# A change to a kernel

A Trainium2 kernel in raw Bass. Each change is traced through the code before it is run; then its result is given, and at the end why.

## The inputs

From the reference program:

~~~python
kernel_name = 'mk_cond_resid_d2_seqx_r2_609f6d'
_drawn_inputs = setup_inputs
def setup_inputs(seed: int=0):
    np.random.seed(seed)
    _w = jnp.asarray
    def _rec_inputs():
        import jax
        import jax.numpy as jnp
        _rk = jax.random.key(seed)
        x = -0.000125 + 0.9999 * jax.random.normal(jax.random.fold_in(_rk, 1), (2, 2048, 512), jnp.float32)
        _lenS = 2048 - jax.random.randint(jax.random.fold_in(_rk, 7), (2,), 0, max(1, 2048 // 4) + 1, jnp.int32)
        _lenS2 = 2048 - jax.random.randint(jax.random.fold_in(_rk, 8), (2,), 0, max(1, 2048 // 4) + 1, jnp.int32)
        cond_1024 = -0.00493535 + 1.00056 * jax.random.normal(jax.random.fold_in(_rk, 11), (2, 512), jnp.float32)
        return (x, cond_1024)
    x, cond_1024 = _rec_inputs()
    def _L0_cond_setup():
        import jax, jax.numpy as jnp
        import numpy as np
        N, T, D, H = (64, 256, 512, 512)
        key = jax.random.key(seed)
        k1, k2, k3, k4 = jax.random.split(key, 4)
        x = jax.random.normal(k1, (N, T, D), dtype=jnp.float32)
        h0 = jax.random.normal(k2, (N, H), dtype=jnp.float32)
        Wx = jax.random.normal(k3, (D, H), dtype=jnp.float32) / np.sqrt(D)
        Wh = jax.random.normal(k4, (H, H), dtype=jnp.float32) / np.sqrt(H)
        b = jnp.zeros((H,), dtype=jnp.float32)
        return {'x': x, 'h0': h0, 'Wx': Wx, 'Wh': Wh, 'b': b}
    _L0_cond_all = _L0_cond_setup()
    _L0_cond_in = {k: v for k, v in _L0_cond_all.items() if k in ('Wx', 'Wh', 'b')}
    del _L0_cond_all
    def _L1_cond_setup():
        import jax, jax.numpy as jnp
        import numpy as np
        N, T, D, H = (64, 256, 512, 512)
        key = jax.random.key(seed)
        k1, k2, k3, k4 = jax.random.split(key, 4)
        x = jax.random.normal(k1, (N, T, D), dtype=jnp.float32)
        h0 = jax.random.normal(k2, (N, H), dtype=jnp.float32)
        Wx = jax.random.normal(k3, (D, H), dtype=jnp.float32) / np.sqrt(D)
        Wh = jax.random.normal(k4, (H, H), dtype=jnp.float32) / np.sqrt(H)
        b = jnp.zeros((H,), dtype=jnp.float32)
        return {'x': x, 'h0': h0, 'Wx': Wx, 'Wh': Wh, 'b': b}
    _L1_cond_all = _L1_cond_setup()
    _L1_cond_in = {k: v for k, v in _L1_cond_all.items() if k in ('Wx', 'Wh', 'b')}
    del _L1_cond_all
    return {'x': x, 'cond_1024': cond_1024, 'L0_cond_Wx': _L0_cond_in['Wx'], 'L0_cond_Wh': _L0_cond_in['Wh'], 'L0_cond_b': _L0_cond_in['b'], 'L1_cond_Wx': _L1_cond_in['Wx'], 'L1_cond_Wh': _L1_cond_in['Wh'], 'L1_cond_b': _L1_cond_in['b']}
def setup_inputs(seed=0):
    import zlib
    import numpy as np
    out = dict(_drawn_inputs(seed))
    spreads = {'L0_cond_b': (0.0, 0.1), 'L1_cond_b': (0.0, 0.1)}
    factors = {'cond_1024': 3.199}
    for name, (base, spread) in spreads.items():
        noise = np.random.default_rng([zlib.crc32(name.encode()), seed]).standard_normal(out[name].shape)
        drawn = base * np.exp(spread * noise) if base else spread * noise
        out[name] = jnp.asarray(drawn.astype(out[name].dtype))
    for name, factor in factors.items():
        out[name] = (out[name] * factor).astype(out[name].dtype)
    return out
~~~

## The kernel

This version passes the check below.

~~~python
import concourse.bass as bass
from concourse import mybir
from contextlib import ExitStack
def residual_rnn_pair(nc, x_t, cond_t, wx0, wh0, b0, wx1, wh1, b1, out_t):
    fp32 = mybir.dt.float32
    fp16 = mybir.dt.float16
    ALU = mybir.AluOpType
    ACT = mybir.ActivationFunctionType
    AX = mybir.AxisListType
    P = 128
    D = wx0.shape[0]
    M = D // P
    B = cond_t.shape[1] // M
    U = 16
    CW = M * U * B
    C = x_t.shape[1] // CW
    S = 2
    HI, LO = 0, 1
    NW = 32
    H = 2
    V = 8
    PARTS = (slice(0, 12), slice(12, U))
    BANK = 512
    GROUP = U * S * B
    MH = M // H
    L = (0, 1)
    WSCALE = 4096.0
    BPARTS = 3
    STORES = [32, 32, 32, 16, 8, 4, 2, 1, 1]
    assert sum(STORES) == C
    B_STEPS = 3 * BPARTS - 1
    W_BLOCKS = [(kind, k) for kind in ("x", "h") for k in range(M)]
    assert len(W_BLOCKS) + BPARTS < U
    wx, wh, bias = (wx0, wx1), (wh0, wh1), (b0, b1)
    with ExitStack() as ctx:
        def sb(name, shape, dt):
            return ctx.enter_context(nc.sbuf_tensor(name, shape, dt))
        def sem(name):
            return ctx.enter_context(nc.semaphore(name))
        def per_layer(make, name, *args):
            return [make(f"{name}{l}", *args) for l in L]
        X = sb("X", [P, C * CW], fp32)
        cond = sb("cond", [P, M * B], fp32)
        w_f32 = {(kind, l): sb(f"w_f32_{kind}{l}", [P, M, D], fp32) for l in L for kind in ("x", "h")}
        w_part = {(kind, l): sb(f"w_part_{kind}{l}", [P, M, S, D], fp16) for l in L for kind in ("x", "h")}
        b_f32 = per_layer(sb, "b_f32_", [P, P], fp32)
        b_rest = per_layer(sb, "b_rest_", [P, P], fp32)
        b_tmp = per_layer(sb, "b_tmp_", [P, P], fp16)
        b_part = per_layer(sb, "b_part_", [P, P], fp16)
        b_select = sb("b_select", [P, M, U, B], fp16)
        x_part = per_layer(sb, "x_part_", [P, M, U, S, B], fp16)
        h_wide = per_layer(sb, "h_wide_", [P, M, NW], fp16)
        h_part = [h[:, :, 0:S * B].rearrange("p m (s b) -> p m s b", s=S) for h in h_wide]
        h_chunk = per_layer(sb, "h_chunk_", [P, M, U, B], fp32)
        z_sum = per_layer(sb, "z_sum_", [P, M, B], fp32)
        banks = ctx.enter_context(nc.psum_tensor("banks", [P, (H + 1) * len(L) * BANK], fp32))
        def z_bank(l, h):
            return (l * (H + 1) + H * h) * BANK
        def xw_bank(l):
            return (l * (H + 1) + 1) * BANK
        def xw_at(l, m):
            return xw_bank(l) + m * GROUP
        def z_terms(l, h, u):
            first, second = sorted((z_bank(l, h), xw_at(l, h * MH) + u * S * B))
            return bass.AP(banks, first, [[(H + 1) * len(L) * BANK, P], [GROUP, MH], [1, B],
                                         [second - first, 2], [B, S]])
        cond_loaded = sem("cond_loaded")
        x_first_loaded = sem("x_first_loaded")
        x_rest_loaded = sem("x_rest_loaded")
        b_loaded = per_layer(sem, "b_loaded_")
        wx_loaded = [[sem(f"wx_loaded_{l}_{h}") for h in range(H)] for l in L]
        wh_loaded = [[sem(f"wh_loaded_{l}_{h}") for h in range(H)] for l in L]
        zeroed = sem("zeroed")
        select_step = sem("select_step")
        wx_hi = per_layer(sem, "wx_hi_")
        wh_hi = per_layer(sem, "wh_hi_")
        wx_ready = per_layer(sem, "wx_ready_")
        wh_ready = per_layer(sem, "wh_ready_")
        b_step = sem("b_step")
        h0_hi = sem("h0_hi")
        x_hi = per_layer(sem, "x_hi_")
        x_ready = per_layer(sem, "x_ready_")
        proj_done = per_layer(sem, "proj_done_")
        z_ready = [[sem(f"z_ready_{l}_{h}") for h in range(H)] for l in L]
        sum_ready = [[sem(f"sum_ready_{l}_{h}") for h in range(H)] for l in L]
        tanh_done = [[sem(f"tanh_done_{l}_{h}") for h in range(H)] for l in L]
        h_ready = [[sem(f"h_ready_{l}_{h}") for h in range(H)] for l in L]
        h_used = [[sem(f"h_used_{l}_{part}") for part in range(len(PARTS))] for l in L]
        pool_waited = sem("pool_waited")
        stored = sem("stored")
        def half(h):
            return slice(h * MH, (h + 1) * MH)
        def steps_done(turn, u):
            return turn * U + (u + 1)
        def chunks_done(c):
            return (c + 1) * U
        def used(l, c, part):
            return (c + 1 + l) * U + (PARTS[part].start + 1)
        block = ctx.enter_context(nc.Block())
        FIRST = 2 * CW
        @block.sync
        def _(sp):
            def load_weights(kind, l, w, loaded):
                for h in range(H):
                    sp.dma_start(w_f32[kind, l][:, half(h), :],
                                 w[l].rearrange("(k p) n -> p k n", p=P)[:, half(h), :]).then_inc(loaded[l][h], 16)
            def load_bias(l):
                for part in range(BPARTS):
                    sp.dma_start(b_f32[l][32 * part:32 * part + M, :],
                                 bias[l].rearrange("(m p) -> m p", p=P)).then_inc(b_loaded[l], 16)
            load_weights("x", 0, wx, wx_loaded)
            sp.dma_start(X[:, 0:FIRST], x_t[:, 0:FIRST]).then_inc(x_first_loaded, 16)
            sp.wait_ge(zeroed, 1)
            load_bias(0)
            sp.dma_start(cond[:, :], cond_t).then_inc(cond_loaded, 16)
            load_weights("h", 0, wh, wh_loaded)
            load_bias(1)
            load_weights("x", 1, wx, wx_loaded)
            load_weights("h", 1, wh, wh_loaded)
            sp.dma_start(X[:, FIRST:], x_t[:, FIRST:]).then_inc(x_rest_loaded, 16)
            c = 0
            for n in STORES:
                sp.wait_ge(h_used[1][-1], used(1, c + n - 1, len(PARTS) - 1))
                sp.dma_start(out_t[:, c * CW:(c + n) * CW], X[:, c * CW:(c + n) * CW]).then_inc(stored, 16)
                c += n
            sp.wait_ge(stored, 16 * len(STORES))
        @block.gpsimd
        def _(pool):
            nc.gpsimd.memset(b_select[:, :, :, :], 0.0).then_inc(select_step, 1)
            for part in range(BPARTS):
                pool.wait_ge(select_step, part + 1)
                nc.gpsimd.affine_select(out=b_select[:, :, :, :], in_=b_select[:, :, :, :], compare_op=ALU.not_equal,
                                        fill=WSCALE, base=-32 * part, pattern=[[-1, M], [0, U], [0, B]],
                                        channel_multiplier=1).then_inc(select_step, 1)
            def chunk(c):
                return X[:, bass.ds(c * CW, CW)].rearrange("p (m u b) -> p m u b", m=M, u=U)
            def wait_apart(what, value):
                pool.wait_ge(what, value)
                pool.sem_inc(pool_waited, 1)
            def split_x0(c):
                nc.gpsimd.tensor_copy(x_part[0][:, :, :, HI, :], chunk(c)).then_inc(x_hi[0], 1)
                wait_apart(x_hi[0], c + 1)
                nc.gpsimd.tensor_tensor(x_part[0][:, :, :, LO, :], chunk(c), x_part[0][:, :, :, HI, :],
                                        ALU.subtract).then_inc(x_ready[0], U)
            def add_states(l, c, part):
                now = PARTS[part]
                nc.gpsimd.tensor_tensor(chunk(c)[:, :, now, :], chunk(c)[:, :, now, :], h_chunk[l][:, :, now, :],
                                        ALU.add).then_inc(h_used[l][part], U)
            def split_x1(c, part):
                now = PARTS[part]
                wait_apart(tanh_done[0][-1], steps_done(c, now.stop - 1))
                nc.gpsimd.tensor_tensor(x_part[1][:, :, now, HI, :], chunk(c)[:, :, now, :], h_chunk[0][:, :, now, :],
                                        ALU.add).then_inc(x_hi[1], 1)
                add_states(0, c, part)
                wait_apart(h_used[0][part], used(0, c, part))
                wait_apart(x_hi[1], c * len(PARTS) + part + 1)
                nc.gpsimd.tensor_tensor(x_part[1][:, :, now, LO, :], chunk(c)[:, :, now, :], x_part[1][:, :, now, HI, :],
                                        ALU.subtract).then_inc(x_ready[1], now.stop - now.start)
            def turn(c, split0=True, layer0=True, layer1=True):
                if split0:
                    wait_apart(proj_done[0], c + 1)
                    split_x0(c + 1)
                if layer0:
                    if not isinstance(c, int) or c >= 1:
                        wait_apart(proj_done[1], c)
                    for part in range(len(PARTS)):
                        split_x1(c, part)
                if layer1:
                    for part, now in enumerate(PARTS):
                        wait_apart(tanh_done[1][-1], steps_done(c, now.stop - 1))
                        add_states(1, c - 1, part)
            for l in L:
                for part in range(len(PARTS)):
                    pool.sem_inc(h_used[l][part], used(l, -1, part))
            for h in range(H):
                pool.sem_inc(z_ready[1][h], U)
                pool.sem_inc(sum_ready[1][h], U)
                pool.sem_inc(tanh_done[1][h], U)
            pool.wait_ge(x_first_loaded, 16)
            split_x0(0)
            pool.wait_ge(cond_loaded, 16)
            pool.wait_ge(zeroed, 1)
            start = cond[:, :].rearrange("p (m b) -> p m b", m=M)
            for l in L:
                nc.gpsimd.tensor_copy(h_part[l][:, :, HI, :], start).then_inc(h0_hi, 1)
            for l in L:
                pool.wait_ge(h0_hi, l + 1)
                for h in range(H):
                    nc.gpsimd.tensor_tensor(h_part[l][:, half(h), LO, :], start[:, half(h), :],
                                            h_part[l][:, half(h), HI, :], ALU.subtract).then_inc(h_ready[l][h], l * U + 1)
            turn(0, layer1=False)
            pool.wait_ge(x_rest_loaded, 16)
            with pool.Fori(1, C - 1) as c:
                turn(c)
            turn(C - 1, split0=False)
            pool.sem_inc(x_ready[0], U)
            turn(C, split0=False, layer0=False)
        @block.scalar
        def _(act):
            def convert_weights(l, kind, k):
                loaded, done = (wx_loaded, wx_hi) if kind == "x" else (wh_loaded, wh_hi)
                if k % MH == 0:
                    act.wait_ge(loaded[l][k // MH], 16)
                nc.scalar.activation(w_part[kind, l][:, k, HI, :], w_f32[kind, l][:, k, :], ACT.Copy,
                                     scale=WSCALE).then_inc(done[l], 1)
            for kind, k in W_BLOCKS:
                convert_weights(0, kind, k)
            def step(l, turn, u):
                for part, now in enumerate(PARTS):
                    if u == now.start:
                        act.wait_ge(h_used[l][part], steps_done(turn, u))
                for h in range(H):
                    act.wait_ge(sum_ready[l][h], steps_done(turn, u))
                    nc.scalar.activation(h_part[l][:, half(h), HI, :], z_sum[l][:, half(h), :], ACT.Tanh,
                                         scale=1.0 / WSCALE)
                    nc.scalar.activation(h_chunk[l][:, half(h), u, :], z_sum[l][:, half(h), :], ACT.Tanh,
                                         scale=1.0 / WSCALE).then_inc(tanh_done[l][h], 1)
            for u in range(U):
                step(0, 0, u)
                if u < len(W_BLOCKS):
                    convert_weights(1, *W_BLOCKS[u])
            with act.Fori(1, C) as c:
                for u in range(U):
                    step(0, c, u)
                    step(1, c, u)
            for u in range(U):
                step(1, C, u)
        @block.vector
        def _(dve):
            for l in L:
                nc.vector.memset(b_f32[l][:, :], 0.0)
                nc.vector.memset(b_part[l][:, :], 0.0)
                last = nc.vector.memset(h_wide[l][:, :, :], 0.0)
            last.then_inc(zeroed, 1)
            def split_bias(l, part):
                step = l * B_STEPS + 3 * part
                if part == 0:
                    dve.wait_ge(b_loaded[l], 16 * BPARTS)
                rest = b_rest[l] if part else b_f32[l]
                if part:
                    dve.wait_ge(b_step, step)
                nc.vector.tensor_copy(b_tmp[l][:, :], rest[:, :]).then_inc(b_step, 1)
                dve.wait_ge(b_step, step + 1)
                rows = slice(32 * part, 32 * part + M)
                nc.vector.tensor_copy(b_part[l][rows, :], b_tmp[l][rows, :]).then_inc(b_step, 1)
                if part < BPARTS - 1:
                    nc.vector.tensor_tensor(b_rest[l][:, :], rest[:, :], b_tmp[l][:, :],
                                            ALU.subtract).then_inc(b_step, 1)
            def split_weights(l, kind, k):
                hi, done = (wx_hi, wx_ready) if kind == "x" else (wh_hi, wh_ready)
                dve.wait_ge(hi[l], k + 1)
                nc.vector.scalar_tensor_tensor(
                    out=w_part[kind, l][:, k, LO, :], in0=w_f32[kind, l][:, k, :], scalar=WSCALE,
                    in1=w_part[kind, l][:, k, HI, :], op0=ALU.mult, op1=ALU.subtract).then_inc(done[l], 1)
            for kind, k in W_BLOCKS[:M]:
                split_weights(0, kind, k)
            for part in range(BPARTS):
                split_bias(0, part)
            for kind, k in W_BLOCKS[M:]:
                split_weights(0, kind, k)
            def split_layer1(u):
                if 1 <= u <= len(W_BLOCKS):
                    split_weights(1, *W_BLOCKS[u - 1])
                if 0 < u - len(W_BLOCKS) <= BPARTS:
                    split_bias(1, u - len(W_BLOCKS) - 1)
            registers = [dve.alloc_register(f"due_{n}") for n in range(2)]
            def count(turn, u):
                if isinstance(turn, int):
                    return steps_done(turn, u)
                dve.reg_mov(registers[u % 2], steps_done(turn, u))
                return dve.snap(registers[u % 2])
            def steps(layers, turn, behind=None):
                due = count(turn, 0)
                for u in range(U):
                    now = due
                    for l in layers:
                        for h in range(H):
                            dve.wait_ge(z_ready[l][h], now)
                            nc.vector.tensor_reduce(z_sum[l][:, half(h), :], z_terms(l, h, u), AX.XY,
                                                    ALU.add).then_inc(sum_ready[l][h], 1)
                        if l == layers[-1] and u + 1 < U:
                            due = count(turn, u + 1)
                        for h in range(H):
                            dve.wait_ge(tanh_done[l][h], now)
                            nc.vector.tensor_tensor(h_part[l][:, half(h), LO, :], h_chunk[l][:, half(h), u, :],
                                                    h_part[l][:, half(h), HI, :],
                                                    ALU.subtract).then_inc(h_ready[l][h], 1)
                    if behind:
                        behind(u)
            steps((0,), 0, behind=split_layer1)
            with dve.Fori(1, C) as c:
                steps(L, c)
            steps((1,), C)
        @block.tensor
        def _(pe):
            def project(l):
                into = banks[:, xw_bank(l):xw_bank(l) + M * GROUP]
                last = nc.tensor.matmul(into.rearrange("p (m u s b) -> p m u s b", m=M, u=U, s=S)[:, :, :, HI, :],
                                        b_part[l][:, :], b_select[:, :, :, :],
                                        start=True, stop=False, skip_group_check=True)
                for m in range(M):
                    for k in range(M):
                        for w in range(S):
                            last = nc.tensor.matmul(
                                banks[:, xw_at(l, m):xw_at(l, m) + GROUP],
                                w_part["x", l][:, k, w, m * P:(m + 1) * P],
                                x_part[l][:, k, :, :, :].rearrange("p u s b -> p (u s b)"),
                                start=False, stop=(m, k, w) == (M - 1, M - 1, S - 1), skip_group_check=True)
                last.then_inc(proj_done[l], 1)
            def step(l, n):
                for hk in range(H):
                    pe.wait_ge(h_ready[l][hk], n + 1)
                    for h in range(H):
                        for m in range(MH):
                            at = z_bank(l, h) + m * GROUP
                            for k in range(hk * MH, (hk + 1) * MH):
                                for w in range(S):
                                    last = nc.tensor.matmul(
                                        banks[:, at:at + NW],
                                        w_part["h", l][:, k, w, (h * MH + m) * P:(h * MH + m + 1) * P],
                                        h_wide[l][:, k, :], start=(hk, m, k, w) == (0, 0, 0, 0),
                                        stop=(hk, m, k, w) == (H - 1, MH - 1, M - 1, S - 1), skip_group_check=True)
                        if hk == H - 1:
                            last.then_inc(z_ready[l][h], 1)
            pe.wait_ge(select_step, 1 + BPARTS)
            pe.wait_ge(b_step, B_STEPS)
            pe.wait_ge(wx_ready[0], M)
            pe.wait_ge(x_ready[0], chunks_done(0))
            project(0)
            pe.wait_ge(wh_ready[0], M)
            for t in range(U):
                step(0, t)
            pe.wait_ge(x_ready[0], chunks_done(1))
            pe.wait_ge(sum_ready[0][-1], U)
            project(0)
            pe.wait_ge(b_step, 2 * B_STEPS)
            pe.wait_ge(wx_ready[1], M)
            pe.wait_ge(wh_ready[1], M)
            end = pe.alloc_register("end")
            with nc.Fori(1, C, engines=(mybir.EngineType.PE,)) as c:
                begin = pe.snap(c * U)
                pe.wait_ge(x_ready[1], chunks_done(c - 1))
                pe.wait_ge(sum_ready[1][-1], begin)
                project(1)
                pe.reg_mov(end, begin + U)
                with nc.Fori(begin, end, V, engines=(mybir.EngineType.PE,)) as n:
                    for v in range(V):
                        step(0, n + v)
                        step(1, n + v)
                pe.wait_ge(x_ready[0], chunks_done(c + 1))
                pe.wait_ge(sum_ready[0][-1], begin + U)
                project(0)
            pe.wait_ge(x_ready[1], chunks_done(C - 1))
            pe.wait_ge(sum_ready[1][-1], C * U)
            project(1)
            for u in range(U):
                step(1, C * U + u)
def kernel(x, cond_1024, L0_cond_Wx, L0_cond_Wh, L0_cond_b, L1_cond_Wx, L1_cond_Wh, L1_cond_b):
    import numpy as np
    import concourse.bacc as bacc
    from concourse.bass_utils import run_bass_kernel_spmd
    P, U = 128, 16
    x, cond = np.asarray(x), np.asarray(cond_1024)
    B, T, D = x.shape
    M, C = D // P, T // U
    x_t = x.reshape(B, C, U, M, P).transpose(4, 1, 3, 2, 0).reshape(P, -1)
    cond_t = cond.reshape(B, M, P).transpose(2, 1, 0).reshape(P, -1)
    arrays = {"x_t": x_t, "cond_t": cond_t, "wx0": L0_cond_Wx, "wh0": L0_cond_Wh, "b0": L0_cond_b,
              "wx1": L1_cond_Wx, "wh1": L1_cond_Wh, "b1": L1_cond_b}
    arrays = {name: np.ascontiguousarray(a) for name, a in arrays.items()}
    nc = bacc.Bacc("TRN2", target_bir_lowering=False, num_devices=1)
    ins = [nc.dram_tensor(name, a.shape, mybir.dt.from_np(a.dtype), kind="ExternalInput").ap()
           for name, a in arrays.items()]
    out_t = nc.dram_tensor("out_t", x_t.shape, mybir.dt.float32, kind="ExternalOutput").ap()
    residual_rnn_pair(nc, *ins, out_t)
    r = run_bass_kernel_spmd(nc, [arrays], core_ids=[0])
    got = r.results[0]["out_t"]
    return np.ascontiguousarray(got.reshape(P, C, M, U, B).transpose(4, 1, 3, 2, 0).reshape(B, T, D))
~~~

## The check

Each version is built for the chip and then run in the instruction-level simulator with its race detector on. The run must end, and the outputs must be finite and agree with the reference within bounds. A version can fail by a data race, a semaphore race, a deadlock, NaN or inf, wrong values, a read of memory that it has not written, or a refusal by the build. The simulator fills memory that was never written with NaN and refuses most reads of bytes that still belong to an earlier tile.

## Change 1, to the kernel above

~~~diff
--- before.py
+++ after.py
@@ -19,7 +19,7 @@
     NW = 32
     H = 2
     V = 8
-    PARTS = (slice(0, 12), slice(12, U))
+    PARTS = tuple(slice(u, u + 4) for u in range(0, U, 4))
     BANK = 512
     GROUP = U * S * B
     MH = M // H
@@ -49,6 +49,8 @@
         b_part = per_layer(sb, "b_part_", [P, P], fp16)
         b_select = sb("b_select", [P, M, U, B], fp16)
         x_part = per_layer(sb, "x_part_", [P, M, U, S, B], fp16)
+        x_next = sb("x_next", [P, M, U, B], fp32)
+        x_sum = sb("x_sum", [P, M, U, B], fp32)
         h_wide = per_layer(sb, "h_wide_", [P, M, NW], fp16)
         h_part = [h[:, :, 0:S * B].rearrange("p m (s b) -> p m s b", s=S) for h in h_wide]
         h_chunk = per_layer(sb, "h_chunk_", [P, M, U, B], fp32)
@@ -78,7 +80,9 @@
         wh_ready = per_layer(sem, "wh_ready_")
         b_step = sem("b_step")
         h0_hi = sem("h0_hi")
-        x_hi = per_layer(sem, "x_hi_")
+        x0_hi = sem("x0_hi")
+        x1_next = sem("x1_next")
+        x1_sums = sem("x1_sums")
         x_ready = per_layer(sem, "x_ready_")
         proj_done = per_layer(sem, "proj_done_")
         z_ready = [[sem(f"z_ready_{l}_{h}") for h in range(H)] for l in L]
@@ -138,24 +142,32 @@
                 pool.wait_ge(what, value)
                 pool.sem_inc(pool_waited, 1)
             def split_x0(c):
-                nc.gpsimd.tensor_copy(x_part[0][:, :, :, HI, :], chunk(c)).then_inc(x_hi[0], 1)
-                wait_apart(x_hi[0], c + 1)
+                nc.gpsimd.tensor_copy(x_part[0][:, :, :, HI, :], chunk(c)).then_inc(x0_hi, 1)
+                wait_apart(x0_hi, c + 1)
                 nc.gpsimd.tensor_tensor(x_part[0][:, :, :, LO, :], chunk(c), x_part[0][:, :, :, HI, :],
                                         ALU.subtract).then_inc(x_ready[0], U)
-            def add_states(l, c, part):
-                now = PARTS[part]
-                nc.gpsimd.tensor_tensor(chunk(c)[:, :, now, :], chunk(c)[:, :, now, :], h_chunk[l][:, :, now, :],
-                                        ALU.add).then_inc(h_used[l][part], U)
+            def fetch_x1(c):
+                wait_apart(h_used[0][-1], used(0, c - 1, len(PARTS) - 1))
+                nc.gpsimd.tensor_copy(x_next[:, :, :, :], chunk(c)).then_inc(x1_next, 1)
+                pool.wait_ge(x1_next, c + 1)
             def split_x1(c, part):
                 now = PARTS[part]
-                wait_apart(tanh_done[0][-1], steps_done(c, now.stop - 1))
-                nc.gpsimd.tensor_tensor(x_part[1][:, :, now, HI, :], chunk(c)[:, :, now, :], h_chunk[0][:, :, now, :],
-                                        ALU.add).then_inc(x_hi[1], 1)
-                add_states(0, c, part)
+                parts_done = c * len(PARTS) + (part + 1)
+                pool.wait_ge(tanh_done[0][-1], steps_done(c, now.stop - 1))
+                nc.gpsimd.tensor_tensor(x_part[1][:, :, now, HI, :], x_next[:, :, now, :], h_chunk[0][:, :, now, :],
+                                        ALU.add).then_inc(x1_sums, 1)
+                nc.gpsimd.tensor_tensor(x_sum[:, :, now, :], x_next[:, :, now, :], h_chunk[0][:, :, now, :],
+                                        ALU.add).then_inc(x1_sums, 1)
+                pool.wait_ge(x1_sums, 2 * parts_done)
+                nc.gpsimd.tensor_tensor(x_part[1][:, :, now, LO, :], x_sum[:, :, now, :], x_part[1][:, :, now, HI, :],
+                                        ALU.subtract).then_inc(x_ready[1], now.stop - now.start)
+                nc.gpsimd.tensor_copy(chunk(c)[:, :, now, :], x_sum[:, :, now, :]).then_inc(h_used[0][part], U)
+            def add_states(c, part):
+                now = PARTS[part]
+                wait_apart(tanh_done[1][-1], steps_done(c + 1, now.stop - 1))
                 wait_apart(h_used[0][part], used(0, c, part))
-                wait_apart(x_hi[1], c * len(PARTS) + part + 1)
-                nc.gpsimd.tensor_tensor(x_part[1][:, :, now, LO, :], chunk(c)[:, :, now, :], x_part[1][:, :, now, HI, :],
-                                        ALU.subtract).then_inc(x_ready[1], now.stop - now.start)
+                nc.gpsimd.tensor_tensor(chunk(c)[:, :, now, :], chunk(c)[:, :, now, :], h_chunk[1][:, :, now, :],
+                                        ALU.add).then_inc(h_used[1][part], U)
             def turn(c, split0=True, layer0=True, layer1=True):
                 if split0:
                     wait_apart(proj_done[0], c + 1)
@@ -163,12 +175,12 @@
                 if layer0:
                     if not isinstance(c, int) or c >= 1:
                         wait_apart(proj_done[1], c)
+                    fetch_x1(c)
                     for part in range(len(PARTS)):
                         split_x1(c, part)
                 if layer1:
-                    for part, now in enumerate(PARTS):
-                        wait_apart(tanh_done[1][-1], steps_done(c, now.stop - 1))
-                        add_states(1, c - 1, part)
+                    for part in range(len(PARTS)):
+                        add_states(c - 1, part)
             for l in L:
                 for part in range(len(PARTS)):
                     pool.sem_inc(h_used[l][part], used(l, -1, part))
@@ -308,20 +320,22 @@
                                 start=False, stop=(m, k, w) == (M - 1, M - 1, S - 1), skip_group_check=True)
                 last.then_inc(proj_done[l], 1)
             def step(l, n):
-                for hk in range(H):
-                    pe.wait_ge(h_ready[l][hk], n + 1)
-                    for h in range(H):
-                        for m in range(MH):
-                            at = z_bank(l, h) + m * GROUP
-                            for k in range(hk * MH, (hk + 1) * MH):
-                                for w in range(S):
-                                    last = nc.tensor.matmul(
-                                        banks[:, at:at + NW],
-                                        w_part["h", l][:, k, w, (h * MH + m) * P:(h * MH + m + 1) * P],
-                                        h_wide[l][:, k, :], start=(hk, m, k, w) == (0, 0, 0, 0),
-                                        stop=(hk, m, k, w) == (H - 1, MH - 1, M - 1, S - 1), skip_group_check=True)
-                        if hk == H - 1:
-                            last.then_inc(z_ready[l][h], 1)
+                def multiply(hk, *blocks):
+                    for m in blocks:
+                        at = z_bank(l, m // MH) + m % MH * GROUP
+                        for k in range(hk * MH, (hk + 1) * MH):
+                            for w in range(S):
+                                last = nc.tensor.matmul(
+                                    banks[:, at:at + NW], w_part["h", l][:, k, w, m * P:(m + 1) * P],
+                                    h_wide[l][:, k, :], start=(hk, m % MH, k, w) == (0, 0, 0, 0),
+                                    stop=(hk, m % MH, k, w) == (H - 1, MH - 1, M - 1, S - 1), skip_group_check=True)
+                    return last
+                pe.wait_ge(h_ready[l][0], n + 1)
+                multiply(0, 0, 1, 2)
+                pe.wait_ge(h_ready[l][1], n + 1)
+                multiply(1, 0, 1).then_inc(z_ready[l][0], 1)
+                multiply(0, 3)
+                multiply(1, 2, 3).then_inc(z_ready[l][1], 1)
             pe.wait_ge(select_step, 1 + BPARTS)
             pe.wait_ge(b_step, B_STEPS)
             pe.wait_ge(wx_ready[0], M)
~~~

### Trace

1. The hunks, in order.
 - `PARTS` goes from two slices (0–12, 12–16) to four of 4. This touches `h_used[l][part]` (now 8 semaphores), `used(...)`, the ACT waits and the store waits.
 - New fp32 SBUF tensors `x_next` and `x_sum` are [128, 4, 16, 2], 512 bytes per partition each.
 - Semaphores: `x_hi` is replaced by `x0_hi`, `x1_next` and `x1_sums`.
 - Pool: `fetch_x1` is new, `split_x1` goes through `x_next` and `x_sum`, and `add_states` serves layer 1 only.
 - `turn` calls `fetch_x1(c)` and loops over four parts.
 - PE `step`: the order of the output blocks within a step changes. This touches the z banks, `h_wide`, `h_ready` and `z_ready`.

2. Constants: M=4, B=2, U=16, CW=128, C=128, GROUP=64, MH=2. The new tensors add 1 KiB per partition. The semaphores total 58.

3. Part counts. `h_used[l][part]` is seeded with `used(l, -1, part)`: l=0 gives 1, 5, 9, 13 and l=1 gives 17, 21, 25, 29. ACT waits for `steps_done(turn, u)` at u = 0, 4, 8, 12. Layer 0 turn 0 needs 1, 5, 9, 13, which the seeds meet. Turn 1 needs 17, 21, 25, 29, one increment of U each, given by chunk 0. Layer 1 turn 1 is met by its seeds, and turn 2 needs 33 and up, given by `add_states(0, part)` in Pool turn 1. The first store, c+n-1=31, waits for (31+2)*16+13=541; 29+16*32=541. The counts agree.

4. `x_next`. Can `fetch_x1(c)` overwrite it while the sums of chunk c-1 read it? The last part of chunk c-1 waits `x1_sums` for 2*(4(c-1)+4)=8c, which is every increment issued so far. Both readers of every part are therefore finished. The copy is itself waited for with `pool.wait_ge(x1_next, c + 1)`: 1 at c=0, 65 at c=64, 128 at c=127. Closed.

5. `x_sum`. Each part's two sums raise `x1_sums`; c=0 part 0 waits for 2, part 3 for 8, and c=127 part 3 for 1024. The LO subtraction and the copy back both follow that wait, so the cross-core hazard that the Trainium skill's GPSIMD page describes for consecutive Pool instructions is covered. Is the next chunk's write of the same slice ordered after the copy that reads it? ACT waits `h_used[0][part]`, raised by that copy, at `now.start`, and Pool waits `tanh_done[0][-1]` for the end of that part before writing `x_sum`. That chain closes it.

6. `chunk(c)`. The copy back overwrites bytes that `fetch_x1` read (waited for) and that `split_x0(c)`'s LO operation read. That operation raises `x_ready[0]`, the projection waits for it, and Pool waits `proj_done[0]` for c+1 in turn c. In turn 127 there is no such wait, but `proj_done[1]` at 127 follows PE's `project(0)` for chunk 127. The later layer-1 add waits `h_used[0][part]` for used(0, c-1, part), which is the c-th copy. Ordered.

7. `x_part[1]`. HI is fp16(x+h), `x_sum` is the fp32 sum, and LO is their difference, so the values are the old ones. `x_ready[1]` rises 4×4=16 per chunk, as PE's `chunks_done(c - 1)` expects. Writing is held by `proj_done[1]` at c. The new Pool operands are all in SBUF, with three free dimensions.

8. A cycle? Pool turn c needs layer-0 tanh of turn c, then layer-1 tanh of turn c. ACT turn c needs `h_used` raised in Pool turn c-1. PE iteration c needs `x_ready[1]` from Pool turn c-1. Nothing points forward, so no deadlock appears.

9. PE banks. For l=0 the z banks are 0 and 2, with the projection in bank 1. `multiply(0, 0, 1, 2)` has start at m=0 and m=2, the first matmul of each bank. m=3 is at column 64 of bank 2, has no start, and first writes in `multiply(0, 3)`. The Trainium skill's PSUM page says that a start clears the bits of the whole bank, so m=3 overwrites on its first matmul and adds afterwards. Its columns 64–95 do not meet m=2's 0–31. All of k=0..3 and both weight parts are summed for every m, and the stops fall on m=1 and m=3. The sums are right.

10. Is the start at m=2 ordered after DVE's read of the second z bank of the step before? DVE issues both reductions before the subtraction that raises `h_ready[l][0]`, and it drains between operations. The m=3 writes come later still.

11. `h_wide` readers against its next writers. In the old order, every matmul that reads k=0,1 (hk=0, all four output blocks) came before the matmul that raised `z_ready[l][0]`. After it came only reads of k=2,3. In the new order:
`multiply(1, 0, 1).then_inc(z_ready[l][0], 1)`
`multiply(0, 3)`
`multiply(1, 2, 3).then_inc(z_ready[l][1], 1)`
`multiply(0, 3)` has k in range(0, 2) and reads `h_wide[l][:, 0:2, :]`, four matmuls issued after the increment.

12. Who writes those bytes next, and behind what? Take layer 0, n=0. DVE waits `z_ready[0][0]` for 1, reduces half 0 and raises `sum_ready[0][0]` to 1. Only after that does it wait for `z_ready[0][1]`. ACT in `step(0, 0, 0)`, h=0, waits `h_used[0][0]` (seeded at 1) and `sum_ready[0][0]` for 1, then runs
`nc.scalar.activation(h_part[l][:, half(h), HI, :], z_sum[l][:, half(h), :], ACT.Tanh, ...)`.
half(0) is k=0,1 and HI is columns 0–1 of each 32-wide row, inside what `multiply(0, 3)` reads.

13. Can another wait order them? ACT's h=0 activation has no wait on `z_ready[0][1]`, `sum_ready[0][1]` or a later PE semaphore. `h_used[0][0]` concerns Pool's use of `h_chunk`. PE has no wait between the increment and `multiply(0, 3)` that holds ACT back. In-order matmul completion shows that the matmuls before the increment are done, and says nothing about those after it. The write and the four reads are thus unordered, and every step of both layers repeats the pattern.

14. DVE's LO write to half 0 does not share this. It is issued after the reduction of half 1, which waited for `z_ready[l][1]`, raised by the last matmul of the step. The half-1 HI write by ACT waits `sum_ready[l][1]`, hence also `z_ready[l][1]`. Only the HI write of half 0 is exposed.

15. Would it show as values? Four short matmuls follow at once, while DVE's reduction and two semaphore hops stand before the activation, so the numbers may well stay right. The race detector looks for the missing order, which is missing whatever the timing.

16. Weighing. The Pool rewrite, the counts and the PSUM accumulation close. The reordered PE step leaves ACT's write of `h_part[l][:, 0:2, HI, :]` unordered with the reads in `multiply(0, 3)`, first at step 0 of layer 0. The forecast is a data race in SBUF between PE and ACT. What doubt remains is whether the detector reports a pair that is unordered but apart in time.

Verdict before the run: it fails with a data race (chance of passing: 7 in 100).

### Result

The version failed with a data race.

~~~text
RaceCondition: Single-core race (core 0)
WRITE(h_wide_0) without proper synchronization with prior op READ(h_wide_0) which is PE instruction #55, but this WRITE is only synchronized with PE instructions through #53.
Prior Instruction I-1597 :  PE Matmult out=[dt.float32@banks_set+1088:[[3072, 128], [1, 32]]] in=[dt.float16@h_wide_0_set:[[128, 128], [1, 32]], dt.float16@w_part_h0_set+896:[[4096, 128], [1, 128]]] start_tensor_calc=False stop_tensor_calc=False tile_size=(128, 128) tile_position=(0, 0) 
Current Instruction I-414 : ACT Activation wait:S[sum_ready_0_0]>=1 out=[dt.float16@h_wide_0_set:[[128, 128], [32, 2], [1, 2]]] in=[dt.float32@z_sum_0_set:[[8, 128], [1, 4]], 0, 0.000244140625, 0] func=ActivationFunctionType.Tanh 
~~~

## Trying a fix

Steps 11 to 13 found it. Column 1088 is output block m=3, weight offset 896 is k=0, w=1, so instruction #55 belongs to `multiply(0, 3)`. I-414 is ACT's half-0 HI write; its `sum_ready_0_0` chain covers PE only through #53. These reads must precede the half-0 increment.

~~~diff
--- before.py
+++ after.py
@@ -334,6 +334,6 @@
                 multiply(0, 0, 1, 2)
                 pe.wait_ge(h_ready[l][1], n + 1)
+                multiply(0, 3)
                 multiply(1, 0, 1).then_inc(z_ready[l][0], 1)
-                multiply(0, 3)
                 multiply(1, 2, 3).then_inc(z_ready[l][1], 1)
             pe.wait_ge(select_step, 1 + BPARTS)
~~~

All reads of k=0,1 now precede the matmul that raises `z_ready[l][0]`, so ACT's wait covers them in both layers. Three blocks still run before the second `h_ready` wait. The starts at m=0 and m=2, the stops, the sums and every count are unchanged, and no wait is added. What remains is a Pool fault that the first stop at step 0 may have hidden; the traced waits on `x1_next`, `x1_sums` and `h_used` speak against one. Chance of passing: 88 in 100.

The patched version passed the check.

The run confirms that moving `multiply(0, 3)` ahead of the half-0 increment removes the race, and the check finds no further fault; the patched version was not run on a chip. The patch cures the fault. It gives up the overlap of those four matmuls with the half-0 reduction. "must precede" is too strong: ACT could instead wait for `sum_ready[l][1]` before its half-0 HI write.

## Why change 1 failed

A semaphore increment on a matmul covers that matmul and those issued before it, since the Trainium skill's TensorE page states that matmuls complete in program order. It covers none issued later. The old order protected the same ACT line because `z_ready[l][0]` was raised only after all four output blocks had read k=0,1.

The engines of a chip run independently as well, so a chip is exposed too. Whether the values would go wrong there depends on timing, which the run does not show.

The trace in hindsight. Steps 11 to 13 decided it and hold. Step 10 leans on DVE draining between operations, although a Vector instruction that is not held can start before the pipe is empty. The result does not test that support; the patched version only keeps the same order of reductions and subtractions. Step 16's doubt, whether the detector reports a pair apart in time, is settled only in part: it reports this unordered pair by its missing synchronization, but the message prints no times, so it does not show how far apart the two were.

To carry over. When instructions are moved past a semaphore increment, list the bytes that they read or write, and trace the waits to the next conflicting access of those bytes. That increment no longer covers the moved instructions, so something else must order them before that access.
